# A change to a kernel

A Trainium2 kernel in raw Bass. Each change is traced through the code before it is run; then its result is given, and at the end why.

## The inputs

From the reference program:

~~~python
kernel_name = 'mk_metaformer_d2_conv_nchw256_r2_0f2673'
~~~

The reference program's inputs, by name, type and shape:

~~~text
x: float32 [2, 128, 48, 48]
L0_conv_qkv_w: float32 [384]
L0_conv_qkv_b: float32 [384]
L0_conv_out_w: float32 [128, 128]
L0_conv_pos_table: float32 [225, 8]
L0_ffn_router_w: float32 [8, 128]
L0_ffn_w1: float32 [8, 128, 128]
L0_ffn_b1: float32 [8, 128]
L0_ffn_w2: float32 [8, 128, 128]
L0_ffn_b2: float32 [8, 128]
L1_conv_W1: float32 [1, 1, 9, 1, 1]
L1_conv_W2: float32 [32, 1, 9, 9]
L1_conv_conv1_w: float32 [32, 128]
L1_conv_conv1_b: float32 [32]
L1_conv_conv2_w: float32 [128, 32]
L1_conv_conv2_b: float32 [128]
L1_conv_gn1_g: float32 [32]
L1_conv_gn1_b: float32 [32]
L1_conv_gnm_g: float32 [32]
L1_conv_gnm_b: float32 [32]
L1_conv_gn2_g: float32 [128]
L1_conv_gn2_b: float32 [128]
L1_ffn_gate_w: float32 [128, 16]
L1_ffn_gate_b: float32 [16]
L1_ffn_w1: float32 [16, 128, 256]
L1_ffn_w2: float32 [16, 128, 256]
L1_ffn_w3: float32 [16, 256, 128]
~~~

## The kernel

This version passes the check below. Parts that the changes do not touch are left out, as marked.

~~~python
import concourse.bass as bass
from concourse import mybir
from contextlib import ExitStack
def metaformer_program(nc, x_tok, params, consts, pos_bias, out_wT, conv1_wT, conv2_wT, w2_rows, w1_conv,
                       router_wT, gate_wT, gate_b, moe0_w1, moe0_w2, moe0_b1, moe0_b2, moe1_w12, moe1_w3, out):
    fp32 = mybir.dt.float32
    i32 = mybir.dt.int32
    ALU = mybir.AluOpType
    ACT = mybir.ActivationFunctionType
    AX = mybir.AxisListType.X
    ds = bass.ds
    P = 128
    NB = 2
    IMG = 48
    NT = IMG * IMG
    TT = NT // P
    HEADS, HD, WS, WK = 8, 16, 4, 8
    NW = IMG // WS
    HW_ = NW // 2
    STEPS = 2 * NW
    Q = WS * WS
    KEYS = WK * WK
    GRID = NW + 1
    GROW = GRID * Q
    TG = 3
    NG = TT // TG
# ... lines 27 to 33 left out
    DG = TG * P
    DN = NB * NG * EX[0]
    DLAG, DRING = 4, 5
    ROWS = EX[0] * TG
# ... lines 38 to 43 left out
    with ctx:
        def sb(name, shape, dt=fp32):
            return ctx.enter_context(nc.sbuf_tensor(name, shape, dt))
        def S(name):
            if name not in names:
                names[name] = ctx.enter_context(nc.semaphore(name))
            return names[name]
        banks = [ctx.enter_context(nc.psum_tensor(f"bank{i}", [P, 512], fp32)) for i in range(8)]
# ... lines 52 to 56 left out
        TN = [sb(f"normed{b}", [P, TT, P]) for b in range(NB)]
        QY = [sb(f"qy{b}", [P, NT]) for b in range(NB)]
        big = sb("padded_or_w12", [P, EX[1] * 512 + 4 * RING * P])
        KG = [big[:, b * GRID * GROW:(b + 1) * GRID * GROW].rearrange("p (y n) -> p y n", n=GROW) for b in range(NB)]
        W = HW_ * KEYS
        o = NB * GRID * GROW
        VT = [big[:, o + k * W:o + (k + 1) * W].rearrange("p (n c) -> p n c", c=P) for k in range(4)]
        o += 4 * W
        QBD = [big[:, o + k * W:o + (k + 1) * W].rearrange("p (w m) -> p w m", m=P // 2) for k in range(4)]
        W12 = big[:, 0:EX[1] * 512].rearrange("p (e h) -> p e h", h=512)
        W3 = sb("w3", [P, EX[1], 2, P])
        n = EX[0] * P
        moe0 = sb("moe0_or_conv1", [P, 2 * n])
        W1E, W2E = (moe0[:, k * n:(k + 1) * n].rearrange("p (e c) -> p e c", c=P) for k in range(2))
        B1C = sb("moe0_b1", [P, EX[0]])
        B2D = sb("moe0_b2", [ROWS, DG])
        CM = [sb(f"chan_major{b}", [P, NT]) for b in range(NB)]
        o = 2 * HALF
        HC = [sb("conv_mid", [P, 2, HALF]), moe0[:, 0:o].rearrange("p (h n) -> p h n", n=HALF)]
        HP = [sb("conv_padded", [P, CB, CX]), moe0[:, o:o + CB * CX].rearrange("p (a x) -> p a x", x=CX)]
        gath = sb("gathered_or_att", [P, 2 * TT * P])
        G = [gath[:, k * TT * P:(k + 1) * TT * P].rearrange("p (t c) -> p t c", c=P) for k in range(2)]
        GB_ = [gath[:, k * 4 * DG:(k + 1) * 4 * DG].rearrange("p (e n) -> p e n", n=DG) for k in range(3)]
        SB_, PE_ = ([gath[:, (2 * k + h) * W:(2 * k + h + 1) * W] for h in range(2)] for k in range(2))
        PN_ = [gath[:, (4 + k) * W:(5 + k) * W] for k in range(4)]
        att2 = sb("att2_or_moe", [P, 14 * P])
        PTB = gath[:, 8 * W:12 * W]
        PTS = [PTB[:, 2 * h * W:2 * (h + 1) * W].rearrange("p (n w m) -> p n w m", w=2, m=P) for h in range(2)]
        OS = [att2[:, (2 + h) * W:(3 + h) * W].rearrange("p (a h w q) -> p a h w q", a=2, h=2, q=Q) for h in range(2)]
        TOEP = sb("toeplitz", [P, KA * KX, P])
        CON = sb("consts", [P, 5 * P + HEADS // 2 + 2 + 32 + 7 * 32 + EMAX + J + TT + RING])
        IDN, TRI, ONE, G2, G8 = (CON[:, k * P:(k + 1) * P] for k in range(5))
        o = 5 * P
        HM, PAR, I32, DJ = CON[:, o:o + 4], CON[:, o + 4:o + 6], CON[:, o + 6:o + 38], CON[:, o + 38:o + 38 + 224]
        o += 38 + 224
        REV, JI, T128 = CON[:, o:o + EMAX], CON[:, o + EMAX:o + EMAX + J], CON[:, o + EMAX + J:o + EMAX + J + TT]
        o += EMAX + J + TT
        POW = CON[:, o:o + RING]
        PRM = sb("params", [P, 16])
        (QW, QB, KW, KB, VW, VB, C1B, N1G, N1B, NMG, NMB, C2B, N2G, N2B) = (PRM[:, k:k + 1] for k in range(14))
        QS = sb("q_scaled", [P, 2])
        BIAS = sb("pos_bias", [P, KEYS])
        OWT = sb("out_w", [P, P])
        OWP = sb("out_w_parity", [P, 2, P])
        C1W = sb("conv1_w", [P, C4])
        C2W = sb("conv2_w", [P, P])
        W2R = sb("conv_rows", [P, 12, KX])
        W1C = sb("conv_chan", [P, 9])
        BAND = sb("band", [P, 32])
        BND = sb("band_term", [P, 32])
        RW = [sb("router_w", [P, EX[0]]), sb("gate_w", [P, EX[1]])]
        GB = sb("gate_b", [P, EX[1]])
        MXS = sb("score_max", [P, 2, HW_])
# ... lines 110 to 119 left out
        COMB = sb("combine", [P, NG, EX[0], TG])
# ... lines 121 to 142 left out
        def of_step(a, wy, hf):
            return a[:, :].rearrange("p (r w h q) -> p r w h q", w=HW_, h=2, q=Q)[:, wy, :, hf, :]
# ... lines 145 to 147 left out
                return (n - k, b, s // 2) if 0 <= b < NB else None
            step(n % 2, at)
        block = ctx.enter_context(nc.Block())
        def groups(kind, *where):
            return [(kind, *where, g) for g in range(NG)]
        def every(start, step, pieces):
            return [(start + int(k * step), piece) for k, piece in enumerate(pieces)]
        def taps(b, first, last):
            return [("XT", b, m, min(m + 3, last)) for m in range(first, last, 3)]
        def normed(*ln):
            return [("LN", *ln), ("SQ", *ln), ("LV", *ln), *groups("LT", *ln)]
        def choice(l, b, first, last):
            return [("RC", l, b, k) for k in range(first, last)]
        def routing(l, b):
            return [*normed("LR", l, b), *groups("RT", l, b), ("LG", l, b), ("RC", l, b, 0), ("RE", l, b)]
        def beside(kind, first, last, pieces):
            marks = {}
            for n, piece in pieces:
                marks.setdefault(n, []).append(piece)
            assert all(first <= n < last for n in marks)
            for n in range(first, last):
                yield (kind, n)
                yield from marks.get(n, ())
        half, shared = DN // 2, NB * STEPS
        order = [("PRE",), *groups("ST", 0), *normed("LNA", 0)]
        for g in range(NG):
            order += [("LNA", 0, g), ("KE", 0, g)]
        order += [("EDGE", 0)]
        order += beside("A", 0, shared + 8, [
            *every(0, 0.5, groups("ST", 1)), (2, ("LN", "LNA", 1)), (2, ("SQ", "LNA", 1)), (3, ("LV", "LNA", 1)), *every(3, 1, groups("LT", "LNA", 1)),
            *every(5, 2, groups("LNA", 1)), *every(6, 2, groups("KE", 1)), (17, ("EDGE", 1)),
            *every(12, 4, groups("YA", 0)), *every(13, 4, groups("YS", 0)),
            (34, ("LN", "LR", 0, 0)), (34, ("SQ", "LR", 0, 0)), (35, ("LV", "LR", 0, 0)), *every(36, 1, groups("LT", "LR", 0, 0)),
            *every(37, 1.5, groups("RT", 0, 0)), (46, ("LG", 0, 0)), (47, ("RC", 0, 0, 0)), (47, ("RE", 0, 0)), *every(48, 1, choice(0, 0, 1, 6)),
            (53, ("RX", 0)), *every(36, 4, groups("YA", 1)[:5]), *every(37, 4, groups("YS", 1)[:5])])
        order += [("YA", 1, NG - 1), ("YS", 1, NG - 1), ("LN", "LR", 0, 1)]
        order += beside("D", 0, half + DLAG, [
            (3, ("SQ", "LR", 0, 1)), (3, ("LV", "LR", 0, 1)), *every(5, 2, groups("LT", "LR", 0, 1)), *every(7, 2, groups("RT", 0, 1)),
            *every(2, 4, groups("AN", "LR", 0, 0)), (19, ("LG", 0, 1)), (20, ("RC", 0, 1, 0)), (21, ("RE", 0, 1)), *every(22, 1, choice(0, 1, 1, 6)),
            (33, ("RX", 1)), *every(28, 4, groups("AN", "LR", 0, 1))])
        order += [("LN", "XL", 0)]
        order += beside("D", half + DLAG, DN + DLAG, [
            (52, ("SQ", "XL", 0)), (52, ("LV", "XL", 0)), *every(53, 1, groups("LT", "XL", 0)), *every(54, 1, groups("XG", 0)),
            *every(56, 2, groups("AN", "XL", 0)), (61, ("XC", 0)), (62, ("XCE", 0)), (62, ("GN", "XC", 0)), (65, ("GS", "XC", 0)), (67, ("GQ", "XC", 0)),
            (69, ("XCH", 0)), *every(71, 1, taps(0, 0, 54)), (89, ("GN", "XM", 0)), (91, ("GS", "XM", 0)), (93, ("GQ", "XM", 0)), (95, ("XMH", 0)),
            *every(96, 1, [("XU", 0, n) for n in range(4)])])
        order += [*normed("XL", 1), *[("XU", 0, n) for n in range(4, 8)], ("GN", "XU", 0), *groups("XG", 1), ("GS", "XU", 0), ("GQ", "XU", 0),
                  ("XC", 1), ("XCE", 1), ("GN", "XC", 1), ("GS", "XC", 1), ("GQ", "XC", 1), ("XCH", 1), *groups("XUH", 0),
                  *taps(1, 0, 9), *groups("XZ", 0), *groups("AN", "XL", 1), *taps(1, 9, 24), *routing(1, 0), *taps(1, 24, 54),
                  *choice(1, 0, 1, 6), ("GN", "XM", 1), ("GS", "XM", 1), ("RP", 0), ("GQ", "XM", 1), ("XMH", 1), ("RS", 0),
                  *[("XU", 1, n) for n in range(8)], ("GN", "XU", 1), ("GS", "XU", 1), ("GQ", "XU", 1), *groups("XUH", 1), *groups("XZ", 1),
                  *routing(1, 1), *choice(1, 1, 1, 6), ("RP", 1), ("RS", 1),
                  *[("M", b) for b in range(NB)], *[("F", b) for b in range(NB)]]
        group_no = {ph: k for k, ph in enumerate(ph for ph in order if ph[0] in ("LNA", "YA", "RT", "LG", "RX", "XG", "XZ"))}
        lns = [ph[1:] for ph in order if ph[0] == "LN"]
        gns = [ph[1:] for ph in order if ph[0] == "GN"]
        normed_by = {"LNA": ("LNA",), "XG": ("XL",), "RT": ("LR",)}
        first_a, last_a = order.index(("A", 0)), order.index(("A", shared + 7))
        in_attention = [first_a < order.index(ph) < last_a for ph in group_no]
        t_banks = []
        for inside in in_attention:
            t_banks.append(0 if inside or not t_banks else 1 - t_banks[-1])
        t_turn = [t_banks[:n].count(k) for n, k in enumerate(t_banks)]
        behind_attention = max(n for n, inside in enumerate(in_attention) if inside) + 1
        def on_act(*ph):
            *ln, g = ph
            return ln[0] in ("LNA", "LR", "XL") and not (g % 2 == 0 and tuple(ln) in (("LNA", 0), ("XL", 1), ("LR", 1, 0), ("LR", 1, 1)))
        lt_of = {k: [ph[1:] for ph in order if ph[0] == "LT" and on_act(*ph[1:]) == k] for k in (False, True)}
        def ln_set(ln):
            return LNV[lns.index(ln) % 2]
        def ln_wait(eng, *ph):
            k = on_act(*ph)
            eng.wait_ge(S("ln_done_act" if k else "ln_done_dve"), lt_of[k].index(ph) + 1)
        def ln_wait_all(eng, *ln):
            for k in (False, True):
                mine = [g for g in range(NG) if on_act(*ln, g) == k]
                if mine:
                    ln_wait(eng, *ln, mine[-1])
        def t_bank(n):
            return banks[t_banks[n]]
        def t_wait_full(eng, n):
            eng.wait_ge(S("t_full"), n + 1)
        def t_wait_read(eng, n):
            eng.wait_ge(S(f"t_read{t_banks[n]}"), t_turn[n] + 1)
        def t_wait_bank(eng, n):
            if t_turn[n]:
                eng.wait_ge(S(f"t_read{t_banks[n]}"), t_turn[n])
            if n >= behind_attention:
                eng.wait_ge(S("attn_y"), NB * NW)
        def t_wait_all_read(eng, *ph):
            last = [group_no[(*ph, g)] for g in range(NG)]
# ... lines 239 to 242 left out
        def normed_group(pe, *ph):
            kind, *where, b, g = ph
            ln_wait(pe, *normed_by[kind], *where, b, g)
            pe_group(pe, group_no[ph], [TN[b][:, g * TG + k, :] for k in range(TG)])
        def pe_group(pe, n, srcs):
            t_wait_bank(pe, n)
            for k, a in enumerate(srcs):
                ins = nc.tensor.transpose(t_bank(n)[:, k * P:(k + 1) * P], a, IDN)
# ... lines 251 to 255 left out
        def gn_cols(ph):
            name, b = ph
            return banks[{"XC": C1, "XM": TAP, "XU": UP}[name][b][0]][:, DG:DG + 2]
# ... lines 259 to 263 left out
        def gather_part(t):
            return t // TG if t < TT - 1 else NG
        def run(**phases):
            for name, *where in order:
# ... lines 268 to 300 left out
        def _(sp):
# ... lines 302 to 318 left out
            def windows_out(b):
                ln_wait_all(sp, "LNA", b)
                two = grid(b)[0:NW].rearrange("(g two) x n c -> two g x n c", two=2)
                tn = TN[b][:, :, :].rearrange("p (g k) c -> p k g c", k=TG)
# ... lines 323 to 335 left out
            def values(n):
                b, s = divmod(n, STEPS)
                row, hf = divmod(s, 2)
# ... lines 339 to 344 left out
                for yb in range(2):
                    src = grid(b)[row + yb][hf:hf + NW].rearrange("(n w x) q c -> w (x q) n c", w=2, x=2)
                    for wl in range(2):
                        p0 = KEYS * wl + 2 * Q * yb
                        sp.dma_start(VT[n % 4][p0:p0 + 2 * Q], src[wl]).then_inc(S(f"v_in{n % 4}"), 16)
# ... lines 350 to 359 left out
            def gates(k):
# ... lines 361 to 363 left out
                rows = comb_dram[b][q * 4 * TG:(q + 1) * 4 * TG, :].rearrange("r p -> (r p)")
# ... lines 365 to 376 left out
                    sp.wait_ge(S("y_ready"), RING * (q + 1) + b * J)
                    sp.dma_start(ys[ds(q, 1)].rearrange("o p r c -> p (o r) c"), YG[h]).then_inc(S(f"ys_out{h}"), 16)
                def load_first(b):
                    sp.wait_ge(S(f"scattered{b}"), 16 * 2 * TT)
                    for q in range(2):
                        load(q, q, b)
                if b == 0:
                    load_first(0)
                turns = (n - 2) // 2
                with sp.Fori(0, turns) as turn:
                    for h in range(2):
                        load(turn * 2 + (2 + h), h)
                        store(turn * 2 + h, h)
                for q in range(2 * turns, n):
                    if q + 2 < n:
                        load(q + 2, q % 2)
                    elif q == n - 1 and b == 0:
                        load_first(1)
                    store(q, q % 2)
            windows_out(0)
            window_right(0)
            for n in range(NB * STEPS):
                values(n)
                if n == 3:
                    window_bottom(0)
                if n == 8:
                    windows_out(1)
                if n == 10:
                    window_right(1)
                if n == 13:
                    window_bottom(1)
            combine_rows(0)
            sp.wait_ge(S("probs"), NB * STEPS)
            gates(0)
            sp.wait_ge(S("p_transposed"), NB * STEPS)
            gates(1)
            sp.wait_ge(S("weighed"), NB * STEPS)
            gates(2)
            sp.wait_ge(S("attn_y"), NB * NW)
            sp.wait_ge(S("scores"), NB * STEPS)
            for k in range(3, 4 * NG):
                gates(k)
                if k - 3 < EX[1] // 2:
                    e = 2 * (k - 3)
                    sp.dma_start(W12[:, e:e + 2], moe1_w12[:, e:e + 2]).then_inc(S("moe1_in"), 16)
                if k == 2 * NG - 1:
                    combine_rows(1)
            sp.wait_ge(S("zeros_set"), 1)
            for b in range(NB):
                zero_fill(b)
            moe(0)
            moe(1)
            for b in range(NB):
                for g in range(NG):
                    sp.wait_ge(S("out_ready"), b * NG + g + 1)
                    sp.dma_start(out[b, :, g * TG:(g + 1) * TG, :], XT[b][:, g * TG:(g + 1) * TG, :]).then_inc(S("out_stored"), 16)
            sp.wait_ge(S("out_stored"), 16 * NB * NG)
        @block.gpsimd
        def _(pool):
            nc.gpsimd.memset(ZER[:, :], 0.0).then_inc(S("zeros_set"), 1)
            nc.gpsimd.memset(HP[0][:, :, :], 0.0).then_inc(S("pad_zero"), 1)
            nc.gpsimd.memset(PTB, 0.0).then_inc(S("pt_zero"), 1)
            pool.wait_ge(S("consts_in"), 64)
            pool.wait_ge(S("small_in"), 16 * 7)
            for a in range(KA):
                for r in range(4):
                    nc.gpsimd.tensor_tensor(TOEP[:, a * KX:(a + 1) * KX, 32 * r:32 * r + 32], I32.unsqueeze(1).broadcast_to([P, KX, 32]),
                                            W2R[:, 4 * a - r + 3, :].unsqueeze(2).broadcast_to([P, KX, 32]), ALU.mult)
            nc.gpsimd.tensor_scalar(BAND[:, :], DJ[:, 0:32], W1C[:, 1:2], None, ALU.mult).then_inc(S("band"), 1)
            for j in range(1, 7):
                nc.gpsimd.tensor_scalar(BND[:, :], DJ[:, 32 * j:32 * j + 32], W1C[:, j + 1:j + 2], None, ALU.mult).then_inc(S("band"), 1)
                pool.wait_ge(S("band"), 2 * j)
                nc.gpsimd.tensor_tensor(BAND[:, :], BAND[:, :], BND[:, :], ALU.add).then_inc(S("band"), 1)
                pool.wait_ge(S("band"), 2 * j + 1)
            for r in range(4):
                blk = TOEP[32 * r:32 * r + 32, KX + KX // 2, 32 * r:32 * r + 32]
                nc.gpsimd.tensor_tensor(blk, blk, BAND[32 * r:32 * r + 32, :], ALU.add).then_inc(S("toeplitz"), 1)
                pool.wait_ge(S("toeplitz"), r + 1)
            def queries(n, b, row):
                if n % STEPS == 0:
                    pool.wait_ge(S("q_ready"), NG * (b + 1))
                if n >= 4:
                    pool.wait_ge(S("scores"), n - 3)
                out_ = QBD[n % 4].rearrange("p w (h q) -> p w h q", q=Q)
                nc.gpsimd.tensor_tensor(out_, of_step(QY[b], row, n % 2).unsqueeze(2).broadcast_to([P, HW_, HEADS // 2, Q]),
                                        HM.unsqueeze(1).unsqueeze(3).broadcast_to([P, HW_, HEADS // 2, Q]),
                                        ALU.mult).then_inc(S("qbd"), 1)
            def shift(n):
                hf = n % 2
                pool.wait_ge(S("maxed"), n + 1)
                sb_ = SB_[hf].rearrange("p (w k) -> p w k", k=KEYS)
                nc.gpsimd.tensor_tensor(sb_, sb_, MXS[:, hf, :].unsqueeze(2).broadcast_to([P, HW_, KEYS]), ALU.subtract).then_inc(S("shifted"), 1)
            def norm(n):
                hf = n % 2
# ... lines 471 to 473 left out
                pn = PN_[n % 4].rearrange("p (w k) -> p w k", k=KEYS)
                pe_ = PE_[hf].rearrange("p (w k) -> p w k", k=KEYS)
                nc.gpsimd.tensor_tensor(pn, pe_, RRC[:, hf, :].unsqueeze(2).broadcast_to([P, HW_, KEYS]), ALU.mult).then_inc(S("probs"), 1)
            def att(hf, at):
# ... lines 478 to 486 left out
            def add_normed(*ph):
                *ln, g = ph
                b, tiles = ln[-1], slice(g * TG, (g + 1) * TG)
                ln_wait(pool, *ph)
                nc.gpsimd.tensor_tensor(XT[b][:, tiles, :], XT[b][:, tiles, :], TN[b][:, tiles, :], ALU.add).then_inc(S(f"normed_added{b}"), 1)
            def dense(n):
                if n < DN:
# ... lines 494 to 497 left out
                    nc.gpsimd.tensor_tensor(HB[n % DRING], HB[n % DRING], GB_[k % 3][:, n % 4, :], ALU.mult).then_inc(S("gated"), 1)
# ... lines 499 to 509 left out
            def gather(b):
# ... lines 511 to 514 left out
                for t in range(TT):
                    if b and t % TG == 0:
                        pool.wait_ge(S("out_ready"), t // TG + 1)
# ... lines 518 to 523 left out
        def _(pe):
            def scores(n, b, row):
                hf = n % 2
                if n % STEPS == 0:
                    t_wait_all_read(pe, "LNA", b)
                pe.wait_ge(S("edge"), b + 1)
                pe.wait_ge(S("qbd"), n + 1)
                if n >= 2:
                    pe.wait_ge(S("biased"), n - 1)
                for w in range(HW_):
                    k0 = (2 * w + hf) * Q
                    for m in (slice(0, P // 2), slice(P // 2, P)):
                        ins = nc.tensor.matmul(banks[2 + hf][m, w * KEYS:(w + 1) * KEYS], QBD[n % 4][m, w, :],
                                               KG[b][m, row:row + 2, k0:k0 + 2 * Q], start=True, stop=True)
                ins.then_inc(S("scores"), 1)
            def transposes(n):
                hf = n % 2
                pe.wait_ge(S("probs"), n + 1)
                if n >= 2:
                    pe.wait_ge(S("pt_out"), n - 1)
                for p in range(HW_ // 2):
                    ins = nc.tensor.transpose(banks[4 + hf][:, p * P:(p + 1) * P], PN_[n % 4][:, p * P:(p + 1) * P], IDN)
                ins.then_inc(S("p_transposed"), 1)
            def weigh(n):
                hf = n % 2
                pe.wait_ge(S(f"v_in{n % 4}"), 64 * (n // 4 + 1))
                pe.wait_ge(S("pt_out"), n + 1)
                if n >= 2:
                    pe.wait_ge(S("o_out"), n - 1)
                for p in range(HW_ // 2):
                    for j in range(4):
                        m = slice(32 * j, 32 * j + 32)
                        ins = nc.tensor.matmul(banks[6 + hf][m, p * 64:(p + 1) * 64], VT[n % 4][:, p, m],
                                               PTS[hf][:, p, :, m], start=True, stop=True)
                ins.then_inc(S("weighed"), 1)
            def project(n, b, row):
                r = row + b * NW
                pe.wait_ge(S("o_out"), n + 1)
                if r:
                    pe.wait_ge(S("attn_y"), r)
                for a in range(2):
                    ins = nc.tensor.matmul(banks[1][:, 0:NW * Q], OWP[:, a, :], OS[row % 2][:, a].rearrange("p h w q -> p (h w q)"),
                                           start=(a == 0), stop=(a == 1))
                ins.then_inc(S("projected"), 1)
            def att(hf, at):
                if at(0) and at(0)[0] == 0:
                    scores(*at(0))
                if hf and at(6):
                    project(*at(6))
                if at(3):
                    transposes(at(3)[0])
                if at(-1):
                    scores(*at(-1))
                if at(4):
                    weigh(at(4)[0])
            def attended(b, g):
                pe.wait_ge(S("attn_y"), b * NW + 2 * g + 2)
                pe_group(pe, group_no[("YA", b, g)], [QY[b][:, (g * TG + k) * P:(g * TG + k + 1) * P] for k in range(TG)])
            def logits(l, b):
# ... lines 583 to 587 left out
                for t in range(TT):
                    ins = nc.tensor.matmul(t_bank(n)[:, t * E:(t + 1) * E], CM[b][:, t * P:(t + 1) * P], RW[l][:, :], start=True, stop=True)
                ins.then_inc(S("t_full"), 1)
            def comb_rows(b):
# ... lines 592 to 595 left out
                nc.tensor.transpose(t_bank(n)[:, 0:P], c[:, 0:P], IDN)
                nc.tensor.transpose(t_bank(n)[0:NG * ROWS - P, P:2 * P], c[:, P:NG * ROWS], IDN).then_inc(S("t_full"), 1)
            def dense(n):
                def hid(n):
# ... lines 600 to 608 left out
                    nc.tensor.matmul(banks[HBANK[n % 2]][:, 0:DG], W1E[:, e, :], CM[b][:, g * DG:(g + 1) * DG],
                                     start=True, stop=True).then_inc(S("h_full"), 1)
                def ym(n):
                    gg, e = divmod(n, EX[0])
                    b, g = divmod(gg, NG)
                    acc = banks[YBANK[gg % 2]]
                    pe.wait_ge(S("gated"), n + 1)
                    if e == 0:
                        if g == 0:
                            pe.wait_ge(S(f"comb_rows{b}"), 16)
                            pe.wait_ge(S("pt_out"), NB * STEPS)
# ... lines 620 to 622 left out
                    for t in range(TG):
                        ins = nc.tensor.matmul(acc[:, t * P:(t + 1) * P], HB[n % DRING][:, t * P:(t + 1) * P], W2E[:, e, :],
                                               start=False, stop=(e == EX[0] - 1 and t == TG - 1))
# ... lines 626 to 630 left out
            def route_b(b):
                E = EX[1]
                pe.wait_ge(S("chosen"), b + 1)
                nc.tensor.matmul(banks[6][:, 0:TT * E], TRI, RT[:, 5, 0:TT * E], start=True, stop=True)
                nc.tensor.matmul(banks[7][:, 0:TT * E], ONE, RT[:, 5, 0:TT * E], start=True, stop=True).then_inc(S("prefix"), 1)
            def moe(b):
# ... lines 637 to 641 left out
                def tx(j, r, h):
# ... lines 643 to 646 left out
                    nc.tensor.transpose(banks[r % 2][:, 0:P], XS[h * RING + r], IDN).then_inc(S("x_transposed"), 1)
                def hid(j, r):
# ... lines 649 to 652 left out
                    for a in range(4):
                        ins = nc.tensor.matmul(banks[2 + r % 2][:, a * P:(a + 1) * P], W12S[r][:, a, :], XTS[r][:, :], start=True, stop=True)
                    ins.then_inc(S("h_full1"), 1)
                def ym(j, r, e):
# ... lines 657 to 661 left out
                    for a in range(2):
                        ins = nc.tensor.matmul(banks[6 + r % 2][:, 0:P], HID[r][:, a * P:(a + 1) * P], W3[:, ds(e, 1), a, :],
# ... lines 664 to 682 left out
            def conv1(b):
# ... lines 684 to 688 left out
                xin = QY[b][:, :].rearrange("p (n y x) -> p n y x", y=WS, x=WS)
                for hh in range(2):
                    for r in range(4):
                        ins = nc.tensor.matmul(banks[C1[b][hh]][32 * r:32 * r + 32, 0:HALF], C1W[:, :],
                                               xin[:, hh * NW * NW // 2:(hh + 1) * NW * NW // 2, r, :], start=True, stop=True)
                ins.then_inc(S("conv1"), 1)
            def taps(b, first, last):
# ... lines 696 to 701 left out
                for m in range(first, last):
                    hh, n = divmod(m, KA * KX)
                    a, kx = divmod(n, KX)
                    ins = nc.tensor.matmul(banks[TAP[b][hh]][:, 0:HALF], TOEP[:, n, :],
# ... lines 706 to 709 left out
            def conv2(b, n):
# ... lines 711 to 718 left out
                nc.tensor.matmul(banks[UP[b][n % k]][:, 0:HALF], C2W[32 * r:32 * r + 32, :], HC[b][32 * r:32 * r + 32, hh, :],
                                 start=True, stop=True).then_inc(S("up"), 1)
            def conv_sum(b, g):
                pe.wait_ge(S("z3_ready"), b * NG + g + 1)
                pe_group(pe, group_no[("XZ", b, g)], [QY[b][:, (g * TG + k) * P:(g * TG + k + 1) * P] for k in range(TG)])
            run(LNA=lambda *w: normed_group(pe, "LNA", *w), A=lambda n: attend(att, n), YA=attended, RT=lambda *w: normed_group(pe, "RT", *w), LG=logits, RX=comb_rows,
                D=dense, RP=route_b, M=moe, XG=lambda *w: normed_group(pe, "XG", *w), XC=conv1, XT=taps, GS=group_stats, XU=conv2, XZ=conv_sum)
        @block.scalar
        def _(act):
            def sqrt_of(*ph):
                act.wait_ge(S("ln_var"), lns.index(ph) + 1)
                lv = ln_set(ph)
                nc.scalar.activation(lv[:, 4, :], lv[:, 3, :], ACT.Sqrt).then_inc(S("ln_std"), 1)
            def normalize(*ph):
                *ln, g = ph
                ln, b = tuple(ln), ln[-1]
                if not on_act(*ph):
                    return
                lv = ln_set(ln)
                act.wait_ge(S("ln_coef"), lns.index(ln) + 1)
                if ln == ("LR", 0, b):
                    act.wait_ge(S(f"window_rows{b}"), 64)
                for t in range(g * TG, (g + 1) * TG):
                    ins = nc.scalar.activation(TN[b][:, t, :], XT[b][:, t, :], ACT.Identity, bias=lv[:, 6, t:t + 1], scale=lv[:, 5, t:t + 1])
                ins.then_inc(S("ln_done_act"), 1)
            def evac(dst, *ph):
                n, g = group_no[ph], ph[-1]
                t_wait_full(act, n)
                t_read(nc.scalar.activation(dst[:, g * TG * P:(g + 1) * TG * P], t_bank(n)[:, 0:TG * P], ACT.Copy), n)
            def lna(b, g):
                if b == 0 and g == 0:
                    act.wait_ge(S("q_scaled"), 1)
                n = group_no[("LNA", b, g)]
                t_wait_full(act, n)
                src = t_bank(n)[:, 0:TG * P]
                nc.scalar.activation(QY[b][:, g * TG * P:(g + 1) * TG * P], src, ACT.Identity, bias=QS[:, 1:2], scale=QS[:, 0:1]).then_inc(S("q_ready"), 1)
            def expo(n):
                hf = n % 2
                act.wait_ge(S("shifted"), n + 1)
                if n >= 2:
                    act.wait_ge(S("probs"), n - 1)
                nc.scalar.activation(PE_[hf], SB_[hf], ACT.Exp).then_inc(S("exps"), 1)
            def outs(n):
                hf = n % 2
                act.wait_ge(S("p_transposed"), n + 1)
                if n == 0:
                    act.wait_ge(S("pt_zero"), 1)
                if n >= 2:
                    act.wait_ge(S("weighed"), n - 1)
                for wl in range(2):
                    k = slice(KEYS * wl, KEYS * (wl + 1))
                    ins = nc.scalar.activation(PTS[hf][k, :, wl, :], banks[4 + hf][k, 0:W].rearrange("p (n m) -> p n m", m=P), ACT.Copy)
                ins.then_inc(S("pt_out"), 1)
            def o_out(n, b, row):
                hf, r = n % 2, row + b * NW
                act.wait_ge(S("weighed"), n + 1)
                if r >= 2 and hf == 0:
                    act.wait_ge(S("projected"), r - 1)
                nc.scalar.activation(OS[row % 2][:, :, hf].rearrange("p a w q -> p w a q"), banks[6 + hf][:, 0:192].rearrange("p (w a q) -> p w a q", a=2, q=Q),
                                     ACT.Identity, bias=VB, scale=VW).then_inc(S("o_out"), 1)
            def y_out(b, row):
                act.wait_ge(S("projected"), row + 1 + b * NW)
                nc.scalar.activation(QY[b][:, :].rearrange("p (r w h q) -> p r w h q", w=HW_, h=2, q=Q)[:, row].rearrange("p w h q -> p h w q"),
                                     banks[1][:, 0:NW * Q].rearrange("p (h w q) -> p h w q", h=2, q=Q), ACT.Copy).then_inc(S("attn_y"), 1)
            def att(hf, at):
                if at(1):
                    expo(at(1)[0])
                if at(5):
                    o_out(*at(5))
                if at(3):
                    outs(at(3)[0])
                if hf == 0 and at(8):
                    y_out(*at(8)[1:])
            def logit_exp(l, b):
                if l == 0:
                    t_wait_read(act, group_no[("LG", l, b)])
                else:
                    act.wait_ge(S("logit_shift"), b + 1)
                nc.scalar.activation(RT[:, 1, 0:TT * EX[l]], RT[:, 0, 0:TT * EX[l]], ACT.Exp).then_inc(S("logit_exp"), 1)
            def dense(n):
                if n < DN:
# ... lines 800 to 803 left out
                    nc.scalar.activation(HB[n % DRING], banks[HBANK[n % 2]][:, 0:DG], ACT.Gelu, bias=B1C[:, e:e + 1]).then_inc(S("gelu"), 1)
            def moe(b):
                def xt(j, r):
# ... lines 807 to 809 left out
                    nc.scalar.activation(XTS[r][:, :], banks[r % 2][:, 0:P], ACT.Copy).then_inc(S("xt_out"), 1)
                def nonlin(j, r):
# ... lines 812 to 814 left out
                    nc.scalar.activation(SG[r % 2][:, :], banks[2 + r % 2][:, 0:256], ACT.Silu).then_inc(S("silu"), 1)
                def tail(j, r, h):
                    act.wait_ge(S("y_full1"), j + 1 + b * J)
                    ys_free(act, b, j, r, h)
                    nc.scalar.activation(YS[h * RING + r], banks[6 + r % 2][:, 0:P], ACT.Copy).then_inc(S("y_ready"), 1)
# ... lines 820 to 835 left out
            def conv1(b):
# ... lines 837 to 839 left out
                for hh in range(2):
                    nc.scalar.activation(HC[b][:, hh, :], banks[C1[b][hh]][:, 0:HALF], ACT.Identity, bias=C1B).then_inc(S("hc_ready"), 1)
# ... lines 842 to 848 left out
            def conv_mid(b):
                norm = gn_coef("XM", b)
                for hh in range(2):
                    ins = nc.scalar.activation(HC[b][:, hh, :], banks[TAP[b][hh]][:, 0:HALF], ACT.Relu, **norm)
                ins.then_inc(S("z_ready"), 1)
            def conv2(b, n):
# ... lines 855 to 857 left out
                nc.scalar.activation(cm[:, hh * NW * NW // 2:(hh + 1) * NW * NW // 2, r, :],
                                     banks[UP[b][n % len(UP[b])]][:, 0:HALF].rearrange("p (n x) -> p n x", x=WS),
                                     ACT.Identity, bias=C2B).then_inc(S("up_out"), 1)
            def conv_out(b, g):
                norm = gn_coef("XU", b)
                cols = slice(g * DG, (g + 1) * DG)
                nc.scalar.activation(QY[b][:, cols], CM[b][:, cols], ACT.Relu, **norm).then_inc(S("z3_ready"), 1)
# ... lines 865 to 869 left out
            run(SQ=sqrt_of, LT=normalize, LNA=lna, A=lambda n: attend(att, n), RT=route_a, RE=logit_exp, D=dense, M=moe,
                XG=lambda b, g: evac(QY[b], "XG", b, g), XCE=conv1, GQ=gn_sqrt, XCH=conv_padded, XMH=conv_mid, XU=conv2, XUH=conv_out)
        @block.vector
        def _(dve):
# ... lines 874 to 878 left out
            tt, ts = nc.vector.tensor_tensor, nc.vector.tensor_scalar
            def tile_stats(b, g):
                for t in range(g * TG, (g + 1) * TG):
# ... lines 882 to 884 left out
            def layer_norm(*ph):
                b, eps = ph[-1], 1e-5 if ph[0] == "LR" else 1e-6
# ... lines 887 to 890 left out
                tt(lv[:, 0, :], me, mo, ALU.add)
                tt(lv[:, 1, :], me, mo, ALU.subtract)
                link(tt(lv[:, 2, :], ve, vo, ALU.add))
                ts(lv[:, 0, :], lv[:, 0, :], 0.5, None, ALU.mult)
                link(tt(lv[:, 1, :], lv[:, 1, :], lv[:, 1, :], ALU.mult))
                link(nc.vector.scalar_tensor_tensor(lv[:, 3, :], lv[:, 1, :], float(P // 4), lv[:, 2, :], ALU.mult, ALU.add))
                ts(lv[:, 3, :], lv[:, 3, :], 1.0 / P, eps, ALU.mult, ALU.add).then_inc(S("ln_var"), 1)
            def coefficients(*ph):
                lv = ln_set(ph)
                dve.wait_ge(S("ln_std"), lns.index(ph) + 1)
                link(nc.vector.reciprocal(lv[:, 5, :], lv[:, 4, :]))
                nc.vector.scalar_tensor_tensor(lv[:, 6, :], lv[:, 0, :], -1.0, lv[:, 5, :], ALU.mult, ALU.mult).then_inc(S("ln_coef"), 1)
            def normalize(*ph):
                *ln, g = ph
                b, lv = ln[-1], ln_set(tuple(ln))
                if on_act(*ph):
                    return
                for t in range(g * TG, (g + 1) * TG):
                    ins = ts(TN[b][:, t, :], XT[b][:, t, :], lv[:, 0, t:t + 1], lv[:, 5, t:t + 1], ALU.subtract, ALU.mult)
                ins.then_inc(S("ln_done_dve"), 1)
            def prepare():
                dve.wait_ge(S("consts_in"), 64)
                ts(QS[:, 0:1], QW, HD ** -0.5, None, ALU.mult)
                ts(QS[:, 1:2], QB, HD ** -0.5, None, ALU.mult).then_inc(S("q_scaled"), 1)
                for a in range(2):
                    ins = ts(OWP[:, a, :], OWT[:, :], PAR[:, a:a + 1], None, ALU.mult)
                link(ins)
            def first_stats(b, g):
                dve.wait_ge(S(f"x_in{b}"), 16)
                tile_stats(b, g)
            def keys(b, g):
                n = group_no[("LNA", b, g)]
                dve.wait_ge(S("q_ready"), b * NG + g + 1)
                t_read(ts(KG[b][:, 2 * g:2 * g + 2, 0:NW * Q], t_bank(n)[:, 0:TG * P].rearrange("p (v n) -> p v n", v=2), KW, KB, ALU.mult, ALU.add), n)
            def edges(k):
                t_wait_all_read(dve, "LNA", k)
                right = KG[k].rearrange("p y (x a e) -> p x y a e", a=WS, e=WS)
                link(nc.vector.tensor_copy(right[:, NW, 0:NW], right[:, NW - 1, 0:NW, :, WS - 1:WS].broadcast_to([P, NW, WS, WS])))
                rows = KG[k].rearrange("p y (x a e) -> p y a x e", a=WS, e=WS)
                nc.vector.tensor_copy(rows[:, NW], rows[:, NW - 1, WS - 1:WS].broadcast_to([P, WS, GRID, WS])).then_inc(S("edge"), 1)
            def three(ap):
                return ap.rearrange("p (w k) -> p w k", k=KEYS)
            def top(n):
                hf = n % 2
                dve.wait_ge(S("scores"), n + 1)
                if n >= 2:
                    dve.wait_ge(S("exps"), n - 1)
                tt(three(SB_[hf]), three(banks[2 + hf][:, 0:W]), BIAS[:, :].unsqueeze(1).broadcast_to([P, HW_, KEYS]), ALU.add).then_inc(S("biased"), 1)
                dve.wait_ge(S("biased"), n + 1)
                nc.vector.tensor_reduce(MXS[:, hf, :], three(SB_[hf]), AX, ALU.max).then_inc(S("maxed"), 1)
            def sums(n):
                hf = n % 2
                dve.wait_ge(S("exps"), n + 1)
                nc.vector.tensor_reduce(RSM[:, hf, :], three(PE_[hf]), AX, ALU.add).then_inc(S("summed"), 1)
                dve.wait_ge(S("summed"), n + 1)
                if n >= 2:
                    dve.wait_ge(S("probs"), n - 1)
                nc.vector.reciprocal(RRC[:, hf, :], RSM[:, hf, :]).then_inc(S("rsum"), 1)
            def att(hf, at):
# ... lines 950 to 953 left out
            def add_group(m, b, g):
                t_wait_full(dve, m)
                xt = XT[b][:, g * TG:(g + 1) * TG, :]
                t_read(tt(xt, xt, t_bank(m)[:, 0:TG * P].rearrange("p (t c) -> p t c", c=P), ALU.add), m)
# ... lines 958 to 966 left out
            def choose(l, b, piece):
# ... lines 968 to 970 left out
                if piece == 0:
                    m = group_no[("LG", l, b)]
                    t_wait_full(dve, m)
                    lg = t_bank(m)[:, 0:c].rearrange("p (t e) -> p t e", e=E)
# ... lines 975 to 977 left out
                    else:
                        t_read(tt(row(0), lg, over_t(GB[:, :]), ALU.add), m)
# ... lines 980 to 982 left out
                if piece == 1:
                    dve.wait_ge(S("logit_exp"), n + 1)
                    link(nc.vector.tensor_reduce(v[0], row(1), AX, ALU.add))
                    link(nc.vector.reciprocal(v[1], v[0]))
                    link(tt(row(1), row(1), over_e(v[1]), ALU.mult))
                if piece in (2, 3):
# ... lines 989 to 991 left out
                    link(tt(row(0), row(0), over_t(REV[:, 0:E]), ALU.mult))
                    link(nc.vector.tensor_reduce(v[2], row(0), AX, ALU.max))
                    link(tt(row(2 + k), row(0), over_e(v[2]), ALU.is_equal))
                    if k == 0:
                        link(nc.vector.scalar_tensor_tensor(row(1), row(2), -2.0, row(1), ALU.mult, ALU.add))
                if piece == 4:
                    if l:
                        tt(row(5), row(2), row(3), ALU.add).then_inc(S("chosen"), 1)
                    link(tt(v[2], v[0], v[1], ALU.add))
# ... lines 1001 to 1003 left out
                    tt(GATE[b][:, 0, :], v[0], v[3], ALU.mult)
                    ins = tt(GATE[b][:, 1, :], v[1], v[3], ALU.mult)
                    if l == 0:
                        link(ins)
                if piece == 5 and l == 0:
                    tt(row(0), row(2), over_e(GATE[b][:, 0, :]), ALU.mult)
                    link(tt(row(1), row(3), over_e(GATE[b][:, 1, :]), ALU.mult))
                    parts = [RT[:, k, 0:c].rearrange("p (g t e) -> p g t e", e=E, t=TG) for k in range(2)]
                    tt(COMB[:, :, :, :].rearrange("p g e t -> p g t e"), parts[0], parts[1], ALU.add).then_inc(S("comb_set"), 1)
            def comb_rows(b):
                m = group_no[("RX", b)]
                t_wait_full(dve, m)
# ... lines 1016 to 1018 left out
                link(nc.vector.tensor_copy(CMS[:, 0:P], t_bank(m)[:, 0:P]))
                t_read(nc.vector.tensor_copy(CMS[0:n, P:2 * P], t_bank(m)[0:n, P:2 * P]), m)
# ... lines 1021 to 1023 left out
            def added(gg):
# ... lines 1025 to 1027 left out
                xt = XT[b][:, g * TG:(g + 1) * TG, :]
                tt(xt, xt, banks[YBANK[gg % 2]][:, 0:DG].rearrange("p (t c) -> p t c", c=P), ALU.add).then_inc(S("y_read"), 1)
# ... lines 1030 to 1035 left out
            def slots(b):
# ... lines 1037 to 1044 left out
                link(nc.vector.tensor_copy(tot, banks[7][:, 0:c].rearrange("p (t e) -> p e t", e=E)))
                link(nc.vector.memset(one[:, :, 0:1], 0.0))
                link(nc.vector.tensor_tensor_scan(RT[:, 4, 0:c], RT[:, 1, 0:c], RT[:, 0, 0:c], 0.0, ALU.mult, ALU.add))
# ... lines 1048 to 1053 left out
                link(nc.vector.tensor_reduce(nt, tmp, AX, ALU.add))
                link(nc.vector.tensor_tensor_scan(en, ONE[:, 0:E], nt, 0.0, ALU.mult, ALU.add))
                link(tt(st, en, nt, ALU.subtract))
                link(nc.vector.scalar_tensor_tensor(RT[:, 4, 0:c].rearrange("p (t e) -> p e t", e=E), st.unsqueeze(2).broadcast_to([P, E, TT]),
                                                    float(P), tot, ALU.mult, ALU.add))
                link(tt(row(4), row(4), banks[6][:, 0:c].rearrange("p (t e) -> p t e", e=E), ALU.add))
                for k in range(2):
                    link(tt(row(0), row(2 + k), row(4), ALU.mult))
                    link(nc.vector.tensor_reduce(v[2], row(0), AX, ALU.add))
# ... lines 1063 to 1068 left out
                for hh in range(2):
                    link(tt(ej, en.unsqueeze(1).broadcast_to([P, jh, E]), JI[:, hh * jh:(hh + 1) * jh].unsqueeze(2).broadcast_to([P, jh, E]), ALU.is_le))
                    link(nc.vector.tensor_reduce(RT[:, 1, hh * jh:(hh + 1) * jh], ej, AX, ALU.add))
                link(nc.vector.tensor_scalar_min(RT[:, 1, 0:J], RT[:, 1, 0:J], float(E - 1)))
                er = RT[:, 1, 0:J].rearrange("p (g r) -> p g r", r=RING)
                link(tt(er, er, POW.unsqueeze(1).broadcast_to([P, WORDS, RING]), ALU.mult))
                link(nc.vector.tensor_reduce(RV4[:, 0:WORDS], er, AX, ALU.add))
                nc.vector.tensor_copy(EPK[b][:, :], RV4[:, 0:WORDS]).then_inc(S(f"experts{b}"), 1)
            def moe(b):
# ... lines 1078 to 1082 left out
                def first(j, r):
# ... lines 1084 to 1086 left out
                    tt(HID[r][:, :], SG[r % 2][:, :], banks[2 + r % 2][:, 256:512], ALU.mult).then_inc(S("hid1"), 1)
# ... lines 1088 to 1099 left out
            def combine(b):
                for g in range(NG):
                    for part in range(g, g + (2 if g == NG - 1 else 1)):
                        tiles = [t for t in range(g * TG, (g + 1) * TG) if gather_part(t) == part]
                        dve.wait_ge(S(f"gathered{part}"), 16 * 2 * len(tiles) * (b + 1))
                        for k in range(2):
                            for t in tiles:
                                ins = nc.vector.scalar_tensor_tensor(XT[b][:, t, :], G[k][:, t, :], GATE[b][:, k, t:t + 1], XT[b][:, t, :], ALU.mult, ALU.add)
# ... lines 1108 to 1110 left out
            def gn(ph, chunks, gamma, beta):
# ... lines 1112 to 1116 left out
                ts(gv[:, 0:1], gv[:, 2:3], 1.0, None, ALU.mult)
                link(tt(gv[:, 4:5], gv[:, 2:3], gv[:, 2:3], ALU.mult))
                tt(gv[:, 1:2], gv[:, 4:5], gv[:, 3:4], ALU.add).then_inc(S("gn_in"), 1)
# ... lines 1120 to 1122 left out
                link(tt(gv[:, 4:5], gv[:, 2:3], gv[:, 2:3], ALU.mult))
                link(tt(gv[:, 5:6], gv[:, 3:4], gv[:, 4:5], ALU.subtract))
                ts(gv[:, 5:6], gv[:, 5:6], 1e-5, None, ALU.add).then_inc(S("gn_var"), 1)
                dve.wait_ge(S("gn_std"), n + 1)
                link(nc.vector.reciprocal(gv[:, 9:10], gv[:, 6:7]))
                link(tt(gv[:, 7:8], gv[:, 9:10], gamma, ALU.mult))
                link(tt(gv[:, 10:11], gv[:, 2:3], gv[:, 7:8], ALU.mult))
# ... lines 1130 to 1133 left out
            def conv_mid(b):
                dve.wait_ge(S("conv2"), b + 1)
                dve.wait_ge(S("hp_ready"), b + 1)
                gn(("XM", b), [banks[TAP[b][hh]][:, 0:HALF] for hh in range(2)], NMG, NMB)
# ... lines 1138 to 1149 left out
            run(PRE=prepare, ST=first_stats, LN=layer_norm, LV=coefficients, LT=normalize, KE=keys, EDGE=edges, A=lambda n: attend(att, n), YA=attended, YS=attended_stats, RC=choose, RX=comb_rows, D=dense, RS=slots, M=moe,
                GN=group_norm, XZ=conv_sum, F=combine)
def constants():
    import numpy as np
    P, E, J, TT = 128, 16, 52, 18
# ... lines 1155 to 1170 left out
    P = 128
# ... lines 1172 to 1210 left out
~~~

## The check

Each version is built for the chip and then run in the instruction-level simulator with its race detector on. The run must end, and the outputs must be finite and agree with the reference within bounds. A version can fail by a data race, a semaphore race, a deadlock, NaN or inf, wrong values, a read of memory that it has not written, or a refusal by the build. The simulator fills memory that was never written with NaN and refuses most reads of bytes that still belong to an earlier tile. The race detector takes semaphore waits and drains, with what follows from them, as order. Queue order serves between TensorE's matmuls and transposes, except in the row-tile case below; on another engine it does not order a compute instruction's write after an earlier compute instruction's read, whatever the distance. It also counts as data races, when nothing orders them, two engines on one PSUM bank and 32-partition quadrant, reads included; two matmuls from different row tiles of one tiling mode into one bank and quadrant; and two Pool instructions in which different Q7 cores both read or both write the same 16 partitions, the cores being counted from each operand's start partition. A wait on an engine's compute instruction covers its earlier compute instructions. Most reads of SBUF or PSUM bytes last written under another tensor's name are refused, padding included.

## Change 1, to the kernel above

~~~diff
--- before.py
+++ after.py
@@ -80,8 +80,7 @@
         SB_, PE_ = ([gath[:, (2 * k + h) * W:(2 * k + h + 1) * W] for h in range(2)] for k in range(2))
         PN_ = [gath[:, (4 + k) * W:(5 + k) * W] for k in range(4)]
         att2 = sb("att2_or_moe", [P, 14 * P])
-        PTB = gath[:, 8 * W:12 * W]
-        PTS = [PTB[:, 2 * h * W:2 * (h + 1) * W].rearrange("p (n w m) -> p n w m", w=2, m=P) for h in range(2)]
+        PTS = [gath[:, (8 + h) * W:(9 + h) * W].rearrange("p (n m) -> p n m", m=P) for h in range(2)]
         OS = [att2[:, (2 + h) * W:(3 + h) * W].rearrange("p (a h w q) -> p a h w q", a=2, h=2, q=Q) for h in range(2)]
         TOEP = sb("toeplitz", [P, KA * KX, P])
         CON = sb("consts", [P, 5 * P + HEADS // 2 + 2 + 32 + 7 * 32 + EMAX + J + TT + RING])
@@ -435,7 +434,6 @@
         def _(pool):
             nc.gpsimd.memset(ZER[:, :], 0.0).then_inc(S("zeros_set"), 1)
             nc.gpsimd.memset(HP[0][:, :, :], 0.0).then_inc(S("pad_zero"), 1)
-            nc.gpsimd.memset(PTB, 0.0).then_inc(S("pt_zero"), 1)
             pool.wait_ge(S("consts_in"), 64)
             pool.wait_ge(S("small_in"), 16 * 7)
             for a in range(KA):
@@ -551,10 +549,11 @@
                 if n >= 2:
                     pe.wait_ge(S("o_out"), n - 1)
                 for p in range(HW_ // 2):
-                    for j in range(4):
-                        m = slice(32 * j, 32 * j + 32)
-                        ins = nc.tensor.matmul(banks[6 + hf][m, p * 64:(p + 1) * 64], VT[n % 4][:, p, m],
-                                               PTS[hf][:, p, :, m], start=True, stop=True)
+                    for wl in range(2):
+                        k, c0 = slice(KEYS * wl, KEYS * (wl + 1)), p * 64 + wl * 32
+                        for j in range(4):
+                            m = slice(32 * j, 32 * j + 32)
+                            ins = nc.tensor.matmul(banks[6 + hf][m, c0:c0 + 32], VT[n % 4][k, p, m], PTS[hf][k, p, m], start=True, stop=True)
                 ins.then_inc(S("weighed"), 1)
             def project(n, b, row):
                 r = row + b * NW
@@ -761,14 +760,9 @@
             def outs(n):
                 hf = n % 2
                 act.wait_ge(S("p_transposed"), n + 1)
-                if n == 0:
-                    act.wait_ge(S("pt_zero"), 1)
                 if n >= 2:
                     act.wait_ge(S("weighed"), n - 1)
-                for wl in range(2):
-                    k = slice(KEYS * wl, KEYS * (wl + 1))
-                    ins = nc.scalar.activation(PTS[hf][k, :, wl, :], banks[4 + hf][k, 0:W].rearrange("p (n m) -> p n m", m=P), ACT.Copy)
-                ins.then_inc(S("pt_out"), 1)
+                nc.scalar.activation(PTS[hf], banks[4 + hf][:, 0:W].rearrange("p (n m) -> p n m", m=P), ACT.Copy).then_inc(S("pt_out"), 1)
             def o_out(n, b, row):
                 hf, r = n % 2, row + b * NW
                 act.wait_ge(S("weighed"), n + 1)
~~~

### Trace

1. The diff, hunk by hunk.
   - Hunk 1: `PTB` goes. `PTS[h]` becomes `gath[:, (8 + h) * W:(9 + h) * W]`, shape [128, 3, 128], without the `w` dim.
   - Hunk 2: Pool's `memset(PTB, 0.0)` and its increment of `pt_zero` go.
   - Hunk 3: in `weigh`, one matmul over 128 partitions per (p, j) becomes two over 64 partitions, for `wl` 0 and 1, into 32 columns each of bank 6+hf.
   - Hunk 4: `outs` loses its `pt_zero` wait, and its two half-partition copies become one copy on 128 partitions.

2. Sizes. IMG = 48 and WS = 4 give NW = 12, HW_ = 6, STEPS = 24. KEYS = 64, so W = 6*64 = 384. `gath` has 2*18*128 = 4608 columns, which is 12W. The old PTS took columns 3072 to 4608. The new PTS[0] takes 3072 to 3456 and PTS[1] 3456 to 3840. No tensor grows, so space is not a concern.

3. Does the new PTS overlap a neighbour? SB_ takes 0 to 2W, PE_ 2W to 4W, and PN_ 4W to 8W. PTS starts at 8W, clear of them. GB_[2] covers 2*4*384 = 3072 to 4608, the old PTB range, and the printed `sp.wait_ge(S("weighed"), NB * STEPS)` stands before `gates(2)`. The final weigh raises `weighed` to 48, and each weigh waits for its `pt_out`, so both the writes and the reads of PTS precede that load. Closed.

4. Is anything now read without being written? The zeros served the off-diagonal halves that the full 128-partition contraction read. The new copy writes `PTS[hf]`, all [128, 3, 128], from `banks[4 + hf][:, 0:W]`. The transposes for p = 0, 1, 2 write columns 0 to 384 of that bank on 128 partitions. The matmul reads `PTS[hf][k, p, m]` with k and m inside 128, p inside 3. Every byte read comes from the copy under the same tensor. The lost memset leaves nothing unwritten there.

5. The waits that went with the memset. `pt_zero` was met by one Pool increment and the printed wait at n = 0. Both go together. No other printed line names it, and columns 3840 to 4608 have no printed reader before GB_[2] fills them. No deadlock arises from the pair.

6. Values for the new product. Old output columns p*64 + w*32 + i came from PTS[:, p, w, 32j + i], with zeros outside the 64 key partitions of w. New columns `c0 = p * 64 + wl * 32` receive the sum over k = 64wl to 64wl+63 of VT[k, p, m]*PTS[k, p, m]. For p = 0: wl = 0 gives columns 0–31, wl = 1 gives 32–63. For p = 2: 128–159 and 160–191. `o_out` still reads columns 0:192. The dropped terms were products with zero, so the arithmetic agrees. `start=True` clears written bits in the bank and quadrant, but every product is a single matmul, so clearing loses nothing.

7. Slot order for PTS. At n = 2, `outs` waits `weighed` at 1, so weigh(0) has read PTS[0]. weigh(n) waits `pt_out` at n + 1, now raised by the single copy. At n = 47 the waits are 46 and 48. The copy reads fp32 PSUM and writes SBUF on ScalarE, with matching [128, 3, 128] shapes; that is legal. `transposes(n)` still waits `pt_out` at n - 1 before overwriting bank 4+hf.

8. Are the new matmul operands legal? The stationary operand has 64 partitions from 0 or 64, and 32 columns; the moving one has the same 64 partitions and 32 columns. Output starts at partition 0, 32, 64 or 96. At these heights, all of these starts are tile positions that the array accepts.

9. Which array tiles do these matmuls occupy? The Trainium skill's TensorE page takes the row position from where the operands start in SBUF and the column position from the output's start partition. So wl = 0 sits at row 0 and wl = 1 at row 64, each 64 rows tall. Both have the same 32-column width, hence one tiling mode. For n = 0, p = 0 the issue order is: (row 0, col 0), (0, 32), (0, 64), (0, 96), then (64, 0), (64, 32), (64, 64), (64, 96).

10. Do different row tiles meet in a bank and quadrant? Take j = 0. wl = 0 writes `banks[6][0:32, 0:32]`; wl = 1 writes `banks[6][0:32, 32:64]`. The columns differ, but the bank is 6 and the quadrant is 0 for both. The Trainium skill's PSUM page says that two TensorE writes from different row tiles of one mode into one bank and quadrant raise a collision, and that software must synchronise them. Disjoint columns do not help, as a collision concerns the bank and quadrant.

11. Does anything order the two? Between them lie only three other matmuls of the same loop. No wait occurs inside the p, wl, j loops; the three waits come before them, and the sole increment follows the last matmul. Queue order among TensorE instructions explicitly excludes row tiles in the check. The same holds for j = 1, 2, 3, for wl = 1 of p = 0 against wl = 0 of p = 1, and in bank 7 for odd n.

12. Comparison with `scores`, which also splits the contraction at 64: there `banks[2 + hf][m, ...]` uses the same `m` for output partitions, so row tile 0 reaches quadrants 0 and 1, and row tile 64 quadrants 2 and 3. The two never share a quadrant. The old `weigh` used all 128 rows, a single row tile. The new `weigh` has neither protection.

13. Weighing. Values, slots, initialisation and semaphores hold. The row-tile conflict occurs at the first weigh(0), on the second group of four matmuls, whatever the schedule, since no wait is present. The forecast is a data race in PSUM bank 6, quadrant 0, between the wl = 0 and wl = 1 matmuls.

Verdict before the run: it fails with a data race (chance of passing: 4 in 100).

### Result

The version failed with a data race.

~~~text
PsumBankConflict: PSUM bank conflict (core 0): PE WRITE(bank6) and the earlier PE WRITE(bank6) both use PSUM bank 6, partitions 0-31, and nothing orders them: the earlier instruction is PE instruction #97 and engine PE is only synchronized with PE instructions through #69. PSUM collision: two Tensor Engine matmuls from different row tiles (stationary operands at SBUF partitions 0 and 64, tiling mode 64x32) write the same PSUM bank quadrant (partitions 0-31 and 0-31) without ordering. The PE array runs different row tiles of one tiling mode concurrently; on trn2 this is NRT error 1004 (PSUM_COLLISION) at 4 or more fp32 columns per matmul and silently wrong sums at 1-2 columns.
Prior Instruction I-1793 :  PE Matmult wait:S[pt_out]>=1 out=[dt.float32@bank6_set:[[512, 32], [1, 32]]] in=[dt.float32@gathered_or_att_set+3072:[[4608, 64], [1, 32]], dt.float32@padded_or_w12_set+5408:[[10240, 64], [1, 32]]] start_tensor_calc=True stop_tensor_calc=True tile_size=(64, 32) tile_position=(0, 0) 
Current Instruction I-1797 :  PE Matmult out=[dt.float32@bank6_set+32:[[512, 32], [1, 32]]] in=[dt.float32@gathered_or_att_set+297984:[[4608, 64], [1, 32]], dt.float32@padded_or_w12_set+660768:[[10240, 64], [1, 32]]] start_tensor_calc=True stop_tensor_calc=True tile_size=(64, 32) tile_position=(64, 0) 
~~~

## Trying a fix

Steps 10 and 11 found this: I-1793 and I-1797 are weigh(0)'s p = 0, j = 0 matmuls from row tiles 0 and 64 into bank 6, partitions 0-31. The repair must make each row switch wait for completion; grouping by `wl` leaves one switch per weigh.

~~~diff
--- before.py
+++ after.py
@@ -549,11 +549,14 @@
                 if n >= 2:
                     pe.wait_ge(S("o_out"), n - 1)
-                for p in range(HW_ // 2):
-                    for wl in range(2):
-                        k, c0 = slice(KEYS * wl, KEYS * (wl + 1)), p * 64 + wl * 32
+                for wl in range(2):
+                    k = slice(KEYS * wl, KEYS * (wl + 1))
+                    if wl:
+                        pe.wait_ge(S("weighed_low"), n + 1)
+                    for p in range(HW_ // 2):
+                        c0 = p * 64 + wl * 32
                         for j in range(4):
                             m = slice(32 * j, 32 * j + 32)
                             ins = nc.tensor.matmul(banks[6 + hf][m, c0:c0 + 32], VT[n % 4][k, p, m], PTS[hf][k, p, m], start=True, stop=True)
-                ins.then_inc(S("weighed"), 1)
+                    ins.then_inc(S("weighed" if wl else "weighed_low"), 1)
             def project(n, b, row):
                 r = row + b * NW
~~~

The wait at n + 1 covers all twelve matmuls of row tile 0 before row tile 64 starts. The next use of the bank, weigh(n + 2), waits `o_out` at n + 1, which follows weigh(n)'s `weighed`. The new semaphore rises once per weigh, before its own wait, so it cannot deadlock. Columns and products stay the same. The remaining risk is the semaphore total or a left-out line that still depended on the removed zeros; both seem small. Chance of passing: 91 in 100.

The patched version passed the check.

The run confirms that the `weighed_low` wait closes the reported conflict and that values and the remaining order hold; the patched version was not run on a chip. The patch cures the fault and keeps the smaller `PTS`. The try's "each row switch wait" is too wide: the switch back in the next weigh goes unguarded, safely, since `banks[6 + hf]` alternates. Separate banks for the halves would avoid this conflict too, but `o_out` would then have to read both; that was not run.

## Why change 1 failed

The deciding rule comes from the Trainium skill's PSUM page: TensorE writes from different row tiles of one tiling mode may not meet unordered in one bank and 32-partition quadrant. Before the change, each weigh matmul contracted all 128 partitions, a single row tile, with the zeroed halves of `PTS` making that contraction right.

A chip would be harmed: the page measured error 1004 at four or more fp32 columns, and these write 32.

The trace in hindsight. Steps 9 to 11 hold and decided the case: two row tiles, one bank and quadrant, and no wait between the pair. The message's offsets agree with the layout: 64*4608 + 3072 = 297984, and 64*10240 + 5408 = 660768. Step 5's claim about readers of the unused columns covers printed lines, and the failing run could not settle it. Nor did that run carry the value argument of step 6 and the later waits of step 7 to the end. The patched version keeps the smaller `PTS` and the same products and still goes without the memset, and its pass bears these arguments out.

To carry over. When a full-height contraction is split into partition halves, check whether the halves, now different row tiles, write the same PSUM bank and 32-partition quadrant; separate columns and TensorE queue order do not protect them.
